# A change to a kernel

A Trainium2 kernel in raw Bass. Each change is traced through the code before it is run; then its result is given, and at the end why.

## The reference

~~~python
import numpy as np
import jax
import jax.numpy as jnp
def _softmax(x, axis=-1):
    return jax.nn.softmax(x, axis=axis)
def _gelu(x):
    return jax.nn.gelu(x, approximate=True)
def _silu(x):
    return jax.nn.silu(x)
def _sigmoid(x):
    return jax.nn.sigmoid(x)
def _layernorm(x, axis=-1, eps=1e-05):
    m = jnp.mean(x, axis=axis, keepdims=True)
    v = jnp.var(x, axis=axis, keepdims=True)
    return (x - m) / jnp.sqrt(v + eps)
def _scatter_add(tgt, idx, src, axis=0):
    return tgt.at[idx].add(src)
def _segment_sum(src, seg, n):
    return jax.ops.segment_sum(src, seg, n)
kernel_name = 'mk_gnn_ffn_d1_gnn_r16_9a5b85'
def setup_inputs(seed: int=0):
    np.random.seed(seed)
    _w = jnp.asarray
    def _rec_inputs():
        import jax
        import jax.numpy as jnp
        _gk = jax.random.key(seed)
        x = -0.0003713 + 1 * jax.random.normal(jax.random.fold_in(_gk, 1), (3125, 256), jnp.float32)
        _s = jax.random.randint(jax.random.fold_in(_gk, 2), (50000,), 0, 3125, jnp.int32)
        _d = jax.random.randint(jax.random.fold_in(_gk, 3), (50000,), 0, 3125, jnp.int32)
        _loop = jnp.arange(3125, dtype=jnp.int32)
        src = jnp.concatenate([_s, _d, _loop])
        dst = jnp.concatenate([_d, _s, _loop])
        _o = jnp.argsort(dst, stable=True)
        src = src[_o]
        dst = dst[_o]
        return (x, src, dst)
    x, src, dst = _rec_inputs()
    def _L0_gnn_setup():
        import jax, jax.numpy as jnp
        import numpy as np
        N_NODES = 3125
        N_EDGES = 50000
        D_IN = 256
        D_HID = 256
        D_OUT = 256
        GAMMA = 0.0
        K_STEPS = 6
        def _spmm(h, src, dst, inv_deg):
            msg = h[src]
            agg = jax.ops.segment_sum(msg, dst, num_segments=h.shape[0])
            return agg * inv_deg[:, None]
        def _linear_diffusion(h, src, dst, gamma=GAMMA, k=K_STEPS):
            n = h.shape[0]
            deg = jax.ops.segment_sum(jnp.ones((src.shape[0],), h.dtype), dst, num_segments=n)
            inv_deg = 1.0 / jnp.clip(deg, 1.0)
            out = h
            term = h
            for i in range(1, k + 1):
                term = (_spmm(term, src, dst, inv_deg) + gamma * term) / float(i)
                out = out + term
            return out
        key = jax.random.key(seed)
        ks = jax.random.split(key, 8)
        h = jax.random.normal(ks[0], (N_NODES, D_IN), dtype=jnp.float32)
        src = jax.random.randint(ks[1], (N_EDGES,), 0, N_NODES, dtype=jnp.int64)
        dst = jax.random.randint(ks[2], (N_EDGES,), 0, N_NODES, dtype=jnp.int64)
        s_in = 1.0 / np.sqrt(D_IN)
        s_hid = 1.0 / np.sqrt(D_HID)
        W_in = jax.random.uniform(ks[3], (D_HID, D_IN), jnp.float32, -s_in, s_in)
        b_in = jax.random.uniform(ks[4], (D_HID,), jnp.float32, -s_in, s_in)
        W_out = jax.random.uniform(ks[5], (D_OUT, D_HID), jnp.float32, -s_hid, s_hid)
        b_out = jax.random.uniform(ks[6], (D_OUT,), jnp.float32, -s_hid, s_hid)
        return {'h': h, 'src': src, 'dst': dst, 'W_in': W_in, 'b_in': b_in, 'W_out': W_out, 'b_out': b_out}
    _L0_gnn_all = _L0_gnn_setup()
    _L0_gnn_in = {k: v for k, v in _L0_gnn_all.items() if k in ('W_in', 'b_in', 'W_out', 'b_out')}
    del _L0_gnn_all
    def _L0_ffn_setup():
        import jax, jax.numpy as jnp
        import numpy as np
        E = 8
        K = 2
        D = 256
        H = 512
        DOUT = 256
        EPS = 1e-05
        key = jax.random.key(seed)
        ks = jax.random.split(key, 9)
        s = 0.02
        return {'x': jax.random.normal(ks[0], (4, 512, D), jnp.float32), 'gamma': 1.0 + 0.05 * jax.random.normal(ks[1], (D,), jnp.float32), 'beta': 0.05 * jax.random.normal(ks[2], (D,), jnp.float32), 'Wr': 0.01 * jax.random.normal(ks[3], (D, E), jnp.float32), 'br': jnp.zeros((E,), jnp.float32), 'W1': s * jax.random.normal(ks[4], (E, D, H), jnp.float32), 'b1': s * jax.random.normal(ks[5], (E, H), jnp.float32), 'W2': s * jax.random.normal(ks[6], (E, H, DOUT), jnp.float32), 'b2': s * jax.random.normal(ks[7], (E, DOUT), jnp.float32)}
    _L0_ffn_all = _L0_ffn_setup()
    _L0_ffn_in = {k: v for k, v in _L0_ffn_all.items() if k in ('gamma', 'beta', 'Wr', 'br', 'W1', 'b1', 'W2', 'b2')}
    del _L0_ffn_all
    return {'x': x, 'src': src, 'dst': dst, 'L0_gnn_W_in': _L0_gnn_in['W_in'], 'L0_gnn_b_in': _L0_gnn_in['b_in'], 'L0_gnn_W_out': _L0_gnn_in['W_out'], 'L0_gnn_b_out': _L0_gnn_in['b_out'], 'L0_ffn_gamma': _L0_ffn_in['gamma'], 'L0_ffn_beta': _L0_ffn_in['beta'], 'L0_ffn_Wr': _L0_ffn_in['Wr'], 'L0_ffn_br': _L0_ffn_in['br'], 'L0_ffn_W1': _L0_ffn_in['W1'], 'L0_ffn_b1': _L0_ffn_in['b1'], 'L0_ffn_W2': _L0_ffn_in['W2'], 'L0_ffn_b2': _L0_ffn_in['b2']}
def reference(x, src, dst, L0_gnn_W_in, L0_gnn_b_in, L0_gnn_W_out, L0_gnn_b_out, L0_ffn_gamma, L0_ffn_beta, L0_ffn_Wr, L0_ffn_br, L0_ffn_W1, L0_ffn_b1, L0_ffn_W2, L0_ffn_b2):
    import jax
    import jax.numpy as jnp
    def _L0_gnn_ref(h, src, dst, W_in, b_in, W_out, b_out):
        import jax, jax.numpy as jnp
        import numpy as np
        N_NODES = 3125
        N_EDGES = 50000
        D_IN = 256
        D_HID = 256
        D_OUT = 256
        GAMMA = 0.0
        K_STEPS = 6
        def _spmm(h, src, dst, inv_deg):
            msg = h[src]
            agg = jax.ops.segment_sum(msg, dst, num_segments=h.shape[0])
            return agg * inv_deg[:, None]
        def _linear_diffusion(h, src, dst, gamma=GAMMA, k=K_STEPS):
            n = h.shape[0]
            deg = jax.ops.segment_sum(jnp.ones((src.shape[0],), h.dtype), dst, num_segments=n)
            inv_deg = 1.0 / jnp.clip(deg, 1.0)
            out = h
            term = h
            for i in range(1, k + 1):
                term = (_spmm(term, src, dst, inv_deg) + gamma * term) / float(i)
                out = out + term
            return out
        x = h @ W_in.T + b_in
        x = jax.nn.silu(x)
        x = _linear_diffusion(x, src, dst)
        x = x @ W_out.T + b_out
        return x
    def _L0_ffn_ref(x, gamma, beta, Wr, br, W1, b1, W2, b2):
        import jax, jax.numpy as jnp
        import numpy as np
        E = 8
        K = 2
        D = 256
        H = 512
        DOUT = 256
        EPS = 1e-05
        mu = jnp.mean(x, axis=-1, keepdims=True)
        var = jnp.mean(jnp.square(x - mu), axis=-1, keepdims=True)
        xn = (x - mu) * jax.lax.rsqrt(var + EPS) * gamma + beta
        logits = jnp.einsum('bsd,de->bse', xn, Wr) + br
        top_vals, top_idx = jax.lax.top_k(logits, K)
        w = jax.nn.softmax(top_vals, axis=-1)
        w_full = jnp.einsum('bsk,bske->bse', w, jax.nn.one_hot(top_idx, E, dtype=w.dtype))
        y = jnp.zeros(x.shape[:-1] + (DOUT,), x.dtype)
        for e in range(E):
            h = jax.nn.gelu(jnp.einsum('bsd,dh->bsh', xn, W1[e]) + b1[e], approximate=False)
            y_e = jnp.einsum('bsh,hd->bsd', h, W2[e]) + b2[e]
            y = y + y_e * w_full[..., e, None]
        return y
    x = x + _L0_gnn_ref(_layernorm(x, axis=-1), src, dst, L0_gnn_W_in, L0_gnn_b_in, L0_gnn_W_out, L0_gnn_b_out)
    x = x + _L0_ffn_ref(_layernorm(x, axis=-1)[None], L0_ffn_gamma, L0_ffn_beta, L0_ffn_Wr, L0_ffn_br, L0_ffn_W1, L0_ffn_b1, L0_ffn_W2, L0_ffn_b2)[0]
    return x
_drawn_inputs = setup_inputs
def setup_inputs(seed=0):
    import zlib
    import numpy as np
    out = dict(_drawn_inputs(seed))
    spreads = {'L0_ffn_br': (0.0, 0.1)}
    factors = {'L0_ffn_gamma': 6.525, 'L0_ffn_beta': 5.26, 'L0_ffn_b1': 8.0, 'L0_ffn_b2': 4.369}
    for name, (base, spread) in spreads.items():
        noise = np.random.default_rng([zlib.crc32(name.encode()), seed]).standard_normal(out[name].shape)
        drawn = base * np.exp(spread * noise) if base else spread * noise
        out[name] = jnp.asarray(drawn.astype(out[name].dtype))
    for name, factor in factors.items():
        out[name] = (out[name] * factor).astype(out[name].dtype)
    return out
~~~

## The kernel

This version passes the check below. Parts that the changes do not touch are left out, as marked.

~~~python
from contextlib import ExitStack
import concourse.bass as bass
from concourse import mybir
F32 = mybir.dt.float32
F16 = mybir.dt.float16
I32 = mybir.dt.int32
I16 = mybir.dt.int16
ALU = mybir.AluOpType
ACT = mybir.ActivationFunctionType
AX = mybir.AxisListType
ROUND = 1.5 * 2.0**23
def gnn_ffn(nc, x, src, dst, edges, W_inT, b_in, W_outT, b_out, gamma, beta, Wr, br, W1, b1, W2, b2, out):
    N, D = x.shape
    E = src.shape[0]
    NP = 125
    T = N // NP
    DK = D // 128
    WIN = 5
# ... lines 19 to 25 left out
    STEPS = 6
# ... lines 27 to 29 left out
    NB = T // WIN
# ... lines 31 to 34 left out
    NE, _, H = W1.shape
    HK = H // 128
    TOP = 2
# ... lines 38 to 40 left out
    FT = (TOP * N + NE * 127) // 128
    TA = 15
    FA = (TOP * TA * NP - NE * 127 + 127) // 128
    FB = FT - FA
# ... lines 45 to 47 left out
    FU = 8
    FR = 4
# ... lines 50 to 52 left out
    HX = 25
    HX_EVERY = 2
    assert N % HX == 0 and T + 1 + HX * HX_EVERY <= 3 * T + 1
    assert FT % FR == 0 and FU < FA - 8
    EU = 5
# ... lines 58 to 67 stand in the diff
    h_dram = nc.dram_tensor("h_dram", (N, D), F32, kind="Internal").ap()
    hx_dram = nc.dram_tensor("hx_dram", (N, D), F32, kind="Internal").ap()
    w16_dram = nc.dram_tensor("w16_dram", (NE * 2 * 128, 2 * WP * D), F16, kind="Internal").ap()
# ... lines 71 to 76 left out
    with ExitStack() as ctx:
        def sb(name, shape, dt):
            return ctx.enter_context(nc.sbuf_tensor(name, shape, dt))
        def sem(name):
            return ctx.enter_context(nc.semaphore(name))
        ADJ = T * T * NP
        REG = 3126
        adj = sb("adj", [128, T * REG], F16)
        v_a = sb("v_a", [128, T * 2 * D], F16)
        v_b = sb("v_b", [128, T * 2 * D], F16)
        ps = ctx.enter_context(nc.psum_tensor("ps", [128, 8, 512], F32))
        def over(buf, at, n, dt, parts=128):
            size = 4 if dt in (F32, I32) else 2
            assert at % size == 0
            v = buf[0:parts, at // 2:at // 2 + n * size // 2]
            return v if dt == F16 else v.bitcast(dt)
        def of_tile(flat, i, u, at, n):
            dt, size = flat.dtype, 2 if flat.dtype == F16 else 4
            tiles = flat.bitcast(mybir.dt.uint8).rearrange("p (i u b) -> p i u b", i=T // WIN, u=WIN)
            group = bass.ds(i, 1) if not isinstance(i, int) else slice(i, i + 1)
# ... lines 97 to 109 left out
        scale = sb("scale", [128, 2], F32)
# ... lines 111 to 182 left out
        x1 = adj[0:NP, :].bitcast(F32).rearrange("p (t r) -> p t r", t=T)[:, :, 0:D]
        XW = 2 * D
# ... lines 185 to 201 left out
        def b2_part(part):
            at = XW // 2 + EW
            return ex32[:, part, at:at + D].rearrange("p a w -> p (a w)")
# ... lines 205 to 212 left out
        fa = taker(v_a)
        ident2 = fa(128, F32)
# ... lines 215 to 226 left out
        gb_max = fa(2, F32)
# ... lines 228 to 232 left out
        sh, ih, g1, g2 = (fa(NE, F32) for _ in range(4))
        b1T = fa(NE * HK, F32)
        b1_top, b1_all = fa(NE, F32), fa(NE, F32)
        tri = fa(NP, F32, NP)
# ... lines 237 to 248 stand in the diff
        xs_r = [xs_f[0:NP, j * 2 * D:(j + 1) * 2 * D] for j in range(WIN)]
        def in_part(part):
            used = [(part * REG + XW) * 2]
# ... lines 252 to 257 left out
        p4, p19, p20, p21, p22, p23 = (in_part(part) for part in (4, 19, 20, 21, 22, 23))
        GA, GB = TOP * TA // CB, TOP * T // CB
        PA, PB = 2 * FA, 2 * FB
        def by_position(take):
            return take(128 * CB, F16, NP).rearrange("p (x c) -> p x c", c=CB)
        oh_pos_a = [by_position(p4), by_position(p4), by_position(p19)]
        oh_pos_b = oh_pos_a[0:2] + [oh_pos_a[2], over(adj, (19 * REG + XW) * 2 + 256 * CB, 128 * CB, F16, NP).rearrange("p (x c) -> p x c", c=CB),
# ... lines 265 to 284 stand in the diff
        h_lo = [fc(H, F16).rearrange("h (b s) -> h b s", b=HK) for _ in range(FR)]
# ... lines 286 to 295 stand in the diff
        node = fe(N, F32, NP).rearrange("e (t p) -> e t p", t=T)
        oh_e = [fe(PARTS[0][1] * NP, F32, NP).rearrange("e (t p) -> e t p", p=NP) for _ in range(EU)]
        rows_e = [fe(D, F32, NP) for _ in range(EU)]
# ... lines 299 to 303 left out
        h_e = fe(T * D, F32, NP).rearrange("p (t f) -> p t f", t=T)
        names = """dst_in w_in_in iotas ident_ok above_ok count_sum count_row_ok count_ok start_ok deg_ok scale_ok
# ... lines 306 to 314 stand in the diff
        x_in = [sem(f"x_in{i}") for i in range(NB)]
        early_out = [sem(f"early_out{r}") for r in range(3)]
# ... lines 317 to 324 stand in the diff
        HALVES = (slice(0, 112), slice(112, NP))
        RB = [0, 1, 2, 0, 1]
        DIGITS_AT, KEYS_AT, FIRST_AT, DEGREES_AT = 3, 3, 5, 4
        ROOTS = ((0, 2 * WIN), (2 * WIN, T))
        PRIOR = [(2, 0), (2, 0), (1, 0), (2, 1), (2, 1)]
        LAST = (STEPS - 1) * T
# ... lines 331 to 333 left out
        def uses(i, u, d):
            w = (u - d) % WIN
            group = i + (u - d - w) // WIN
            return PRIOR[w][0] * group + PRIOR[w][1]
        def need(eng, s, value):
            if not (isinstance(value, int) and value <= 0):
                eng.wait_ge(s, value)
        def loaded(table, most):
            def load(j, eng):
                _, values = nc.values_load_multi_w_load_instructions(
# ... lines 344 to 357 left out
        def rows(flat, w):
            at = w if isinstance(w, int) else None
            return flat[:, slice(at, at + 1) if at is not None else bass.ds(w, 1), :].rearrange("p a f -> p (a f)")
# ... lines 361 to 417 left out
        def _(sp):
# ... lines 419 to 485 left out
            def body(i, u, has):
                m = 5 * i + u
                n = LAST + m
                if has(0):
                    if u == 0:
# ... lines 491 to 496 stand in the diff
                    e, layer = (u - 1) // 2, (u - 1) % 2
                    part = bass.ds(WIN * i - WIN + PARTS_W[e][layer], 1)
                    if u == 1:
                        sp.wait_ge(S["tile_ps"], LAST + 5 * i)
                        for k in range(2):
                            row = b2[bass.ds(2 * i - 2 + k, 1), :].broadcast_to([128, D])
                            sp.dma_start(b2_part(bass.ds(WIN * i - WIN + PARTS_W[k][0], 1)), row).then_inc(S["b2_in"], 16)
                        sp.wait_ge(S["w16_out"], 32 * 2 * NE * 2 + 32)
                    sp.dma_start(w_both(part), w16_v[bass.ds(2 * i - 2 + e, 1), layer:layer + 1, :, :, :].rearrange("a b k n w -> k (a b n w)")
                                 ).then_inc(S["w_in"], 16)
                if has(6):
# ... lines 508 to 528 stand in the diff
            g = nc.gpsimd
            g.iota(iota_g, [[1, N // WIN]], base=0, channel_multiplier=0, allow_small_or_imprecise_dtypes=True)
# ... lines 531 to 535 left out
            g.iota(iota_x, [[1, 128], [0, SL]], base=0, channel_multiplier=0,
                   allow_small_or_imprecise_dtypes=True).then_inc(S["iotas"], 1)
# ... lines 538 to 544 left out
            def sums(n, done):
                part = slice(n * N // HX, (n + 1) * N // HX)
                rows = N // HX
# ... lines 548 to 551 left out
                g.dma_start(hx_dram[part, :], bass.AP(b_out.tensor, 0, [[0, rows], [1, D]]), accum_op=ALU.add).then_inc(S["hx_ok"], 16)
# ... lines 553 to 562 left out
            with pool.If(fast == 0):
# ... lines 564 to 598 left out
                pool.wait_ge(S["hx_ok"], 96 * HX)
            pool.wait_ge(S["term_ok"], 1)
            g.memset(ident2, 0.0)
            g.memset(ident16, 0.0)
            g.memset(ones2, 1.0)
# ... lines 604 to 610 stand in the diff
            g.affine_select(out=ident16, in_=ident16, compare_op=ALU.not_equal, fill=1.0, base=0, pattern=[[-1, 128]], channel_multiplier=1)
            g.affine_select(out=tri, in_=tri, compare_op=ALU.is_gt, fill=0.0, base=0, pattern=[[1, NP]],
                            channel_multiplier=-1).then_inc(S["pool_const"], 1)
            pool.wait_ge(S["f_const"], 80)
            def body(i, u, has):
# ... lines 616 to 618 left out
                if isinstance(i, int) and m == T - 3:
                    pool.wait_ge(S["tile_ps"], LAST + T - 2)
                    g.iota(iota_xc, [[1, 128], [0, CB]], base=0, channel_multiplier=0, allow_small_or_imprecise_dtypes=True)
                    g.iota(chunk16_a.rearrange("p n c -> p (n c)"), [[T, TOP], [1, TA]], base=0, channel_multiplier=0,
                           allow_small_or_imprecise_dtypes=True)
                    g.iota(chunk16, [[CB, T * TOP // CB], [1, CB]], base=0, channel_multiplier=0,
                           allow_small_or_imprecise_dtypes=True).then_inc(S["rt_const"], 1)
                if isinstance(i, int) and m == WIN - 1:
                    pool.wait_ge(S["b1_top_ok"], 1)
                    g.partition_all_reduce(b1_all, b1_top, 128, bass.bass_isa.ReduceOp.max).then_inc(S["b1_all_ok"], 1)
            def add_beta(w, slot):
                pool.wait_ge(S["z_ok"], w + 1)
                g.tensor_tensor(xn2[slot], xn2[slot], be_bc[0:NP, :], ALU.add).then_inc(S["xn2_ok"], 1)
# ... lines 632 to 648 stand in the diff
            add_beta(T - 4, 1)
            gather(3)
# ... lines 651 to 653 left out
            add_beta(T - 2, 3)
            gather(6)
# ... lines 656 to 667 stand in the diff
            for j in range(FA - 8, FT):
                scatter(j)
# ... lines 670 to 672 left out
        def _(act):
# ... lines 674 to 682 left out
            def roots(k):
                t0, t1 = ROOTS[k]
# ... lines 685 to 759 left out
            def step(n0, s, t0, t1):
                raw, _ = w_spare(step_dest(s))
                def tiles(i, pieces):
                    for u in range(WIN):
                        high(n0, s, i, u, u)
                        if pieces and s > 2 and u < WP:
                            act.wait_ge(piece_in[u % 2], 16 * ((s - 1) * NE + (u // 2 + 1)) + 32 * i)
                            act.wait_ge(S["w16_out"], 32 * (i * WP + u + 1) + 32 * NE * 2 * (s - 3))
                            a.activation(w_hi16[:, :], raw[u % 2], ACT.Copy,
                                         scale=sw[:, bass.ds((s - 3) * NE + 2 * i + u // 2, 1)]).then_inc(S["piece_hi"], 1)
# ... lines 770 to 781 left out
            def body(i, u, has):
                m = 5 * i + u
                n = LAST + m
                if isinstance(i, int) and m == WIN:
                    act.wait_ge(S["wsc_ok"], 2)
                if u == WIN - 1 and has(1):
                    act.wait_ge(S["ve_ok"], i + 1)
                    count = WIN - 1 if isinstance(i, int) and i == 0 else WIN
                    a.activation(sd2[:, 0:count], ve2[:, 0:count], ACT.Sqrt).then_inc(S["sd_ok"], 1)
                if has(5):
                    high_rows(m - 5, u, i - 1)
                if has(0):
                    act.wait_ge(S["tile_ps"], n + 1)
                    act.wait_ge(S["h_used"], n + 2)
                    a.activation(t_hi[0:NP, :], ps[0:NP, RB[u], 0:D], ACT.Copy,
                                 scale=cinv[0:NP, STEPS - 1, bass.ds(m, 1)]).then_inc(S["hi_ok"], 1)
# ... lines 798 to 805 stand in the diff
                a.activation(xs_r[slot][:, 0:D], xn2[slot], ACT.Copy, scale=xs_scale[0:NP, 0:1]).then_inc(S["xhi_ok"], 1)
            def transposed_rows(w, k, used, bank=None):
                act.wait_ge(S["xnT_ps"], w + 1)
                need(act, S["lg_ps"], used)
                a.activation(xnT[k], ps[:, 3 + k if bank is None else bank, 0:DK * 128].rearrange("k (b p) -> k b p", b=DK)[:, :, 0:NP], ACT.Copy).then_inc(S["xnT_ok"], 1)
            def by_partition(planes, n, tiles, done):
                act.wait_ge(S["rt_by_c"], done + 1)
                by_p = planes[:, n, 0:tiles, :]
                a.activation(by_p, by_p, ACT.Copy, scale=p_plus1[0:NP, 0:1]).then_inc(S["rt_done"], 1)
            last_step(act, body)
            act.wait_ge(S["ve_ok"], NB + 1)
            a.activation(sd3, ve3, ACT.Sqrt).then_inc(S["sd_ok"], 1)
# ... lines 818 to 822 left out
            def tile(j, e):
# ... lines 824 to 829 left out
                last.then_inc(S["gelu_ok"], 1)
            def between(j):
# ... lines 832 to 839 left out
                if j == 14:
                    by_partition(planes_b, 2, FB, GA + 2)
# ... lines 842 to 850 stand in the diff
                a.activation(xT16[j % XR], ps[:, j % 2, :].bitcast(F16)[:, 0:2 * D].rearrange("k (b s) -> k b s", b=2 * DK),
                             ACT.Copy).then_inc(S["xgT_ok"], 1)
# ... lines 853 to 855 left out
            for j in range(FT):
# ... lines 857 to 860 left out
                between(j)
                if j + 1 == FA:
# ... lines 863 to 879 stand in the diff
            dve.wait_ge(S["dst_in"], 32)
            v.tensor_scalar(key_t[0:NP, :], dst_i32[:, 0:EC].rearrange("p (j g) -> p j g", g=GRAN)[:, :, 0], 1.0 / WIN, 0.5 / WIN - 0.5,
# ... lines 882 to 886 left out
            for j in range(COARSE):
                v.tensor_scalar(above[:, j, :], iota_g[0:NP, :], key[0:NP, j:j + 1], None, ALU.is_gt).then_inc(S["above_ok"], 1)
# ... lines 889 to 900 left out
            def roots(k):
                t0, t1 = ROOTS[k]
# ... lines 903 to 1036 left out
            dve.sem_inc(S["h_used"], 2)
# ... lines 1038 to 1105 left out
            with dve.If(fast == 0):
# ... lines 1107 to 1131 left out
                v.memset(adj[:, :], 0.0)
                v.memset(v_b[:, :], 0.0)
                v.memset(cinv[:, STEPS - 1, :], 0.0)
# ... lines 1135 to 1140 stand in the diff
                v.tensor_reduce(gb_max[:, 0:1], ga_bc, AX.X, ALU.max, apply_absolute_value=True)
                v.tensor_reduce(gb_max[:, 1:2], be_bc, AX.X, ALU.max, apply_absolute_value=True)
                v.drain()
# ... lines 1144 to 1194 left out
                v.tensor_reduce(per_p[:, part, :], both[:, t0:t1, :].rearrange("p t e -> p e t"), AX.X, ALU.add).then_inc(S["cnt_in"], 1)
# ... lines 1196 to 1263 left out
            def places_b():
# ... lines 1265 to 1270 left out
                    v.drain()
                first = s_top.rearrange("p (k t) -> p k t", k=TOP)[:, :, 0:TA]
                v.tensor_tensor(first, first, s_top_a[:, 0:TOP * TA].rearrange("p (k t) -> p k t", k=TOP), ALU.min)
# ... lines 1274 to 1287 stand in the diff
                v.drain()
            def one_plane(planes, n, first, count, oh, chunk):
                def along(row, width):
# ... lines 1291 to 1295 left out
                v.tensor_tensor(by_c, by_p, along(chunk, count), ALU.mult).then_inc(S["rt_by_c"], 1)
            def experts_of(count, ends, first):
# ... lines 1298 to 1307 left out
                v.tensor_scalar(empty[:, 0:count], empty[:, 0:count], ROUND, ROUND, ALU.add, ALU.subtract)
                v.drain()
# ... lines 1310 to 1362 stand in the diff
                v.bn_aggr(mv_t, stats2)
                v.drain()
            def normalise2(w, slot, r):
# ... lines 1366 to 1368 left out
                v.tensor_tensor(xn2[slot], xn2[slot], ga_bc[0:NP, :], ALU.mult).then_inc(S["z_ok"], 1)
            def low_rows(w, slot):
                dve.wait_ge(S["xhi_ok"], w + 1)
                xs = xs_r[slot]
                v.scalar_tensor_tensor(xs[:, D:2 * D], xn2[slot], xs_scale[0:NP, 0:1], xs[:, 0:D],
                                       ALU.mult, ALU.subtract).then_inc(S["xs_ok"], 1)
            def body(i, u, has):
# ... lines 1376 to 1383 left out
                if u == WIN - 1 and has(1):
                    t0, count = (0, WIN - 1) if isinstance(i, int) and i == 0 else (WIN * i - 1, WIN)
                    group = slice(t0, t0 + count) if isinstance(t0, int) else bass.ds(t0, count)
# ... lines 1387 to 1404 left out
                if has(0):
# ... lines 1406 to 1411 left out
                    else:
                        dve.wait_ge(h_in[1], 16 * (2 * ((STEPS - 1) * NB + i) + u // 2 + 1))
                    v.scalar_tensor_tensor(x1[:, bass.ds(m, 1), :].rearrange("p a f -> p (a f)"), t_hi[0:NP, :], scale[0:NP, 1:2],
                                           h_ring[0:NP, u % 2, :], ALU.mult, ALU.add).then_inc(S["h_used"], 1)
# ... lines 1416 to 1420 left out
                if isinstance(i, int) and m == T - 4:
                    second_choice(0, TA - 2)
# ... lines 1423 to 1428 stand in the diff
                    place_a()
# ... lines 1430 to 1435 stand in the diff
            v.tensor_copy(rows(mv2, last), mv_t)
            v.tensor_scalar(ve3, mv_t[:, 1:2], 1 + 1e-5, 1e-5 ** 2, ALU.mult, ALU.add)
# ... lines 1438 to 1440 left out
            dve.wait_ge(S["sd_ok"], NB + 1)
# ... lines 1442 to 1452 left out
            def between(j):
# ... lines 1454 to 1459 left out
                if j == 7:
                    v.drain()
                    first_choice(TA, T)
                if j == 8:
# ... lines 1464 to 1477 stand in the diff
                if j == 13:
                    one_plane(planes_b, 2, FA, FB, oh_pos_b[2], chunk16)
# ... lines 1480 to 1495 stand in the diff
                u, r = j % FU, j % 2
                dve.wait_ge(S["gelu_ok"], j + 1)
# ... lines 1498 to 1523 stand in the diff
            pe.wait_ge(S["iotas"], 1)
            for j in range(COARSE):
# ... lines 1526 to 1709 left out
            def between(j):
# ... lines 1711 to 1714 left out
                if j == 10:
                    pe.wait_ge(S["cnt_in"], 2)
# ... lines 1717 to 1719 left out
                    te.matmul(ps[:, 7, 308:308 + NE], ones2[0:NP, :], per_p[:, 0, :], start=False, stop=True).then_inc(S["cnt_ok"], 1)
                if j == 15:
                    positions(6, 0, planes_b, oh_pos_b, (0, 2), True, False, GA)
                if j == 16:
# ... lines 1724 to 1731 stand in the diff
            pe.wait_ge(S["w_in"], 16 * 2 * NE)
            def transposed(j):
                u, r = j % FU, j % 2
                pe.wait_ge(g_in[u], 16 * (j // FU + 1))
                if 2 <= j < 2 + LAG:
                    pe.wait_ge(S["xgT_ok"], j - 1)
                for b in range(2 * DK):
                    last = te.transpose(ps[:, r, :].bitcast(F16)[:, b * 128:(b + 1) * 128], x_g[u][:, b * 128:(b + 1) * 128], ident16)
                last.then_inc(S["xg_T"], 1)
# ... lines 1741 to 1809 left out
        args.append(nc.dram_tensor(name, a.shape, mybir.dt.from_np(a.dtype), kind="ExternalInput").ap())
# ... lines 1811 to 1816 left out
~~~

## The check

Each version is built for the chip and then run in the instruction-level simulator with its race detector on. The run must end, and the outputs must be finite and agree with the reference within bounds. A version can fail by a data race, a semaphore race, a deadlock, NaN or inf, wrong values, a read of memory that it has not written, or a refusal by the build. The simulator fills memory that was never written with NaN and refuses most reads of bytes that still belong to an earlier tile. The race detector takes semaphore waits and drains, with what follows from them, as order. Queue order serves between TensorE's matmuls and transposes, except in the row-tile case below; on another engine it does not order a compute instruction's write after an earlier compute instruction's read, whatever the distance. It also counts as data races, when nothing orders them, two engines on one PSUM bank and 32-partition quadrant, reads included; two matmuls from different row tiles of one tiling mode into one bank and quadrant; and two Pool instructions in which different Q7 cores both read or both write the same 16 partitions, the cores being counted from each operand's start partition. A wait on an engine's compute instruction covers its earlier compute instructions. Most reads of SBUF or PSUM bytes last written under another tensor's name are refused, padding included.

## Change 1, to the kernel above

~~~diff
--- before.py
+++ after.py
@@ -58,10 +58,9 @@
     PARTS = ((0, (T + 1) // 2), ((T + 1) // 2, T // 2))
     assert EC % EU == 0 and PARTS[0][1] * D <= 7 * 512
     term_dram = nc.dram_tensor("term_dram", (N, D), F32, kind="Internal").ap()
-    xs_dram = nc.dram_tensor("xs_dram", (N, 2 * D), F16, kind="Internal").ap()
-    y_dram = nc.dram_tensor("y_dram", (TOP * N + FT, D), F32, kind="Internal").ap()
+    XS = 2 * D + 16
+    xs_dram = nc.dram_tensor("xs_dram", (N, XS // 2), I32, kind="Internal").ap()
     xs_v = xs_dram.rearrange("(t p) f -> p t f", t=T)
-    y_v = y_dram[0:TOP * N, :].rearrange("(k p t) f -> k p t f", k=TOP, t=T)
     out_v = out.rearrange("(p t) f -> p t f", t=T)
     edge_rows = edges.rearrange("(j g) k -> j (g k)", g=GRAN)
     early_dram = nc.dram_tensor("early_dram", (N, 2 * D), F16, kind="Internal").ap()
@@ -237,12 +236,13 @@
         iota_e8 = fa(NE, F32, NP)
         tile_row, spare_row = fa(FT, F32), fa(FT, F32)
         p_plus1 = fa(1, F32)
-        w_top1, w_top2 = fa(T, F32, NP), fa(T, F32, NP)
+        w_rows = fa(T * (XS - 2 * D), F16, NP).rearrange("p (t f) -> p t f", t=T)
+        w_pair = w_rows.bitcast(F32)
+        w_part, w_slot = fa(FR, F32), fa(FR, F32)
         idx_g, idx_s = fa(FT, I32), fa(FT, I32)
         exp_of, part_of = fa(FT, I32), fa(FT, I32)
-        low_scatters = fa(1, I32, 1)
         oh1, oh2, tmp1, tmp2, both, rank = (fa(T * NE, F32, NP).rearrange("p (t e) -> p t e", t=T) for _ in range(6))
-        m1, m2, n1, ex2, den, swap, w_a, w_b = (fa(T, F32, NP) for _ in range(8))
+        m1, m2, n1, ex2, den = (fa(T, F32, NP) for _ in range(5))
         xn2 = [fa(D, F32, NP) for _ in range(WIN)]
         xnT = [fa(DK * NP, F32).rearrange("k (b p) -> k b p", b=DK) for _ in range(2)]
         xs_f = fa(WIN * 2 * D, F16)
@@ -265,20 +265,19 @@
                                     by_position(p23)]
         planes_a = p19(GA * CB * PA, F16, NP).rearrange("p (n y c) -> p n y c", y=PA, c=CB)
         iota_xc = by_position(p22)
+        is_first, is_second = p22(FT, F32), p22(FT, F32)
         sum_a, sum_b = (p20(T * NE, F32, NP).rearrange("p (t e) -> p t e", t=T) for _ in range(2))
-        s_top, s_top_a, s_all, s_tile, s_pin = (p20(T * TOP, F32, NP) for _ in range(5))
+        s_top, s_top_a, s_tile, s_pin = (p20(T * TOP, F32, NP) for _ in range(4))
         pin16, tile16, chunk16 = (p20(T * TOP, F16, NP).rearrange("p (n c) -> p n c", c=CB) for _ in range(3))
         chunk16_a = p20(TA * TOP, F16, NP).rearrange("p (n c) -> p n c", c=CB)
         per_p = p20(2 * NE, F32, NP).rearrange("p (a e) -> p a e", a=2)
         totals, tiles_a, tiles_b, tiles_c, k_a, k_128, base_128 = (p20(NE, F32) for _ in range(7))
         ends_a = p20(NE + 1, F32)
-        low_top = p20(1, F32, NP)
-        low_end = p20(1, F32, 1)
-        tok_p, tok_c, tok_t, dest, empty, expert = (p21(FB, F32) for _ in range(6))
+        tok_p, tok_c, tok_t, empty, expert = (p21(FB, F32) for _ in range(5))
         le_tiles = p21(FB * NE, F32).rearrange("p (j e) -> p j e", e=NE)
         fc = taker(v_b)
         assert FU == 8
-        x_g = [over(adj, ((9 if u < 4 else 14) * REG + XW) * 2 + u % 4 * 4 * D, 2 * D, F16) for u in range(FU)]
+        x_g = [over(adj, ((9 if u < 4 else 14) * REG + XW) * 2 + u % 4 * 2 * XS, XS, F16) for u in range(FU)]
         xT16 = [fc(2 * D, F16).rearrange("k (b s) -> k b s", b=2 * DK) for _ in range(XR)]
         h_g = [fc(H, F32) for _ in range(2)]
         h_hi = [fc(H, F16).rearrange("h (b s) -> h b s", b=HK) for _ in range(FR)]
@@ -286,10 +285,7 @@
         planes_b = fc(GB * CB * PB, F16, NP).rearrange("p (n y c) -> p n y c", y=PB, c=CB)
         at_y = ((T - 1) * REG + XW) * 2
         y_sb = [over(adj, at_y + r * D * 4, D, F32) for r in range(FR)]
-        assert XW + 2 * WIN * D <= REG
-        Y_PARTS = ((19, 20, 21, 22, 23), (0, 1, 2, 3, 5))
-        y_in = [[over(adj, (Y_PARTS[k][i] * REG + XW) * 2, WIN * D, F32, NP).rearrange("p (t f) -> p t f", t=WIN) for k in range(TOP)]
-                for i in range(NB)]
+        assert XW + 4 * XS <= REG
         fe = taker(adj)
         src_e, dst_i = fe(EC, I32, NP), fe(EC, I32, NP)
         dst_e = fe(EC, F32, NP)
@@ -306,9 +302,9 @@
             early_back early_hi gathered keys_ok keyT_ps keyT_q stats_ok std_ok bound_ok ball_ok xn_ok xT_ps xT_ok h_ps
             silu_ok hw_ps hi_act h_act v_ready oh_ready win_ps win_out tile_ps hi_ok psum_read h_used f_const pool_const bo_mat
             ve_ok sd_ok z_ok xn2_ok xnT_ps xnT_ok lg_ps lg_ok xhi_ok xs_ok piece_used piece_hi w16_out
-            b2_in w_in w_top_ok w_all_ok b1_top_ok b1_all_ok wsc_ok hx_ok ex_in ex_ok cnt_in cnt_ok rt_const rt_by_c rt_done tables_ok tok_ps idx_ok low_in low_ps low_ok
+            b2_in w_in w_top_ok w_all_ok b1_top_ok b1_all_ok wsc_ok hx_ok ex_in ex_ok cnt_in cnt_ok rt_const rt_by_c rt_done tables_ok tok_ps idx_ok wts_ok w_rows_in
             pool_turn cover_sum cover_ps cover_ok term_ok e_const e_in e_col e_oh e_mm e_acc e_read e_term e_rows
-            xg_T xgT_ok ffn_h gelu_ok hs_ok ffn_y y_ok y2_ok comb_ok""".split()
+            xg_T xgT_ok ffn_h gelu_ok hs_ok ffn_y y_ok added""".split()
         S = {n: sem(n) for n in names}
         h_in = [sem(f"h_in{r}") for r in range(2)]
         h_out = [sem(f"h_out{r}") for r in range(3)]
@@ -317,8 +313,6 @@
         xs_out = [sem(f"xs_out{r}") for r in range(WIN)]
         piece_in = [sem(f"piece_in{r}") for r in range(2)]
         g_in = [sem(f"g_in{r}") for r in range(FU)]
-        y_out = [sem(f"y_out{r}") for r in range(FR)]
-        yc_in = [[sem(f"y{k}_in{i}") for i in range(NB)] for k in range(TOP)]
         out_sem = sem("out_sem")
         e_gathered = [sem(f"e_gathered{r}") for r in range(EU)]
         block = ctx.enter_context(nc.Block())
@@ -491,6 +485,8 @@
                         sp.wait_ge(S["h_used"], n + 2)
                     elif u > 1:
                         sp.wait_ge(S["h_used"], n + 1)
+                    if u == 0 and (not isinstance(i, int) or i > 0):
+                        nodes_out(i - 1)
                     sp.dma_start(h_ring[0:NP, u % 2, :],
                                  hx_v[:, bass.ds(m, 1), :].rearrange("p a f -> p (a f)")).then_inc(h_in[u % 2], 16)
                 if has_unit(i, u):
@@ -508,21 +504,22 @@
                     rows_out(m - 6, (u - 6) % WIN)
             def rows_out(w, slot):
                 sp.wait_ge(S["xs_ok"], w + 1)
-                sp.dma_start(rows(xs_v, w), xs_r[slot]).then_inc(xs_out[slot], 16)
+                sp.dma_start(rows(xs_v[:, :, 0:D], w), xs_r[slot].bitcast(I32)).then_inc(xs_out[slot], 16)
+            def nodes_out(i):
+                group = slice(WIN * i, WIN * i + WIN) if isinstance(i, int) else bass.ds(WIN * i, WIN)
+                for part in HALVES:
+                    sp.dma_start(out_v[part, group, :], x1[part, group, :]).then_inc(out_sem, 16)
+            def weights_out(t0, t1, done):
+                sp.wait_ge(S["wts_ok"], done)
+                sp.dma_start(xs_v[:, t0:t1, D:XS // 2], w_rows.bitcast(I32)[:, t0:t1, :]).then_inc(S["w_rows_in"], 16)
             last_step(sp, body)
+            weights_out(0, TA, 1)
+            sp.wait_ge(S["h_used"], LAST + T + 2)
+            nodes_out(NB - 1)
             for w in range(T - 6, T):
                 rows_out(w, w % WIN)
-            sp.wait_ge(S["low_ok"], 1)
-            landed = sp.value_load(low_scatters, min_val=16, max_val=16 * (FT // FR))
-            for r in range(FR):
-                sp.wait_ge(y_out[r], landed)
-            for i in range(NB):
-                for part in HALVES:
-                    sp.dma_start(y_in[i][0][part], y_v[0, part, i * WIN:(i + 1) * WIN, :]).then_inc(yc_in[0][i], 16)
-            for i in range(NB):
-                sp.wait_ge(S["comb_ok"], i + 1)
-                for part in HALVES:
-                    sp.dma_start(out_v[part, i * WIN:(i + 1) * WIN, :], x1[part, i * WIN:(i + 1) * WIN, :]).then_inc(out_sem, 16)
+            weights_out(TA, T, 2)
+            sp.wait_ge(S["added"], 16 * FT)
             sp.wait_ge(out_sem, 32 * NB)
         @block.gpsimd
         def _(pool):
@@ -604,7 +601,7 @@
             g.memset(tri, 1.0)
             g.iota(iota_e8, [[1, NE]], base=-NE, channel_multiplier=0, allow_small_or_imprecise_dtypes=True)
             g.iota(tile_row, [[1, FT]], base=0, channel_multiplier=0, allow_small_or_imprecise_dtypes=True)
-            g.iota(spare_row, [[1, FT]], base=TOP * N, channel_multiplier=0, allow_small_or_imprecise_dtypes=True)
+            g.iota(spare_row, [[0, FT]], base=N, channel_multiplier=1, allow_small_or_imprecise_dtypes=True)
             g.iota(p_plus1, [[0, 1]], base=1, channel_multiplier=1, allow_small_or_imprecise_dtypes=True).then_inc(S["bo_mat"], 1)
             pool.wait_ge(S["bo_mat"], 1)
             g.affine_select(out=ident2, in_=ident2, compare_op=ALU.not_equal, fill=1.0, base=0, pattern=[[-1, 128]], channel_multiplier=1)
@@ -632,17 +629,21 @@
             last_step(pool, body)
             for r in range(WIN):
                 pool.wait_ge(xs_out[r], 16 * (TA // WIN))
+            pool.wait_ge(S["w_rows_in"], 16)
             pool.wait_ge(S["idx_ok"], 1)
             def gather(j):
                 u = j % FU
                 if j >= FU:
                     pool.wait_ge(S["xg_T"], j - FU + 1)
-                g.indirect_dma_start(x_g[u], None, xs_dram[0:TA * NP, :] if j < FA else xs_dram,
+                    pool.wait_ge(S["hs_ok"], j - FU + 1)
+                g.indirect_dma_start(x_g[u].bitcast(I32), None, xs_dram[0:TA * NP, :] if j < FA else xs_dram,
                                      bass.IndirectOffsetOnAxis(ap=idx_g[:, j:j + 1], axis=0)).then_inc(g_in[u], 16)
             def scatter(j):
                 r = j % FR
                 pool.wait_ge(S["y_ok"], j + 1)
-                g.indirect_dma_start(y_dram, bass.IndirectOffsetOnAxis(ap=idx_s[:, j:j + 1], axis=0), y_sb[r], None).then_inc(y_out[r], 16)
+                need(pool, S["added"], 16 * j)
+                g.indirect_dma_start(out, bass.IndirectOffsetOnAxis(ap=idx_s[:, j:j + 1], axis=0), y_sb[r], None,
+                                     bounds_check=N - 1, oob_is_err=False, compute_op=ALU.add).then_inc(S["added"], 16)
             for j in range(3):
                 gather(j)
             add_beta(T - 5, 0)
@@ -656,12 +657,14 @@
             add_beta(T - 1, 4)
             for j in range(7, 10):
                 gather(j)
+            pool.wait_ge(out_sem, 32 * NB)
             for j in range(FA - 8):
                 scatter(j)
                 if j + 10 < FA:
                     gather(j + 10)
             for r in range(WIN):
                 pool.wait_ge(xs_out[r], 16 * NB)
+            pool.wait_ge(S["w_rows_in"], 32)
             pool.wait_ge(S["idx_ok"], 2)
             for j in range(FA, FA + 3):
                 gather(j)
@@ -798,8 +801,13 @@
                 if has(6):
                     transposed_rows(m - 6, twin(u, 6), earlier(m, u, 6))
                 if isinstance(i, int) and m == T - 2:
+                    exponents(0, TA, 1)
                     for c in range(GA):
                         by_partition(planes_a, c, FA, c)
+                    a.activation(gb_max, gb_max, ACT.Sqrt)
+            def exponents(t0, t1, done):
+                act.wait_ge(S["ex_in"], done)
+                a.activation(ex2[:, t0:t1], m2[:, t0:t1], ACT.Exp).then_inc(S["ex_ok"], 1)
             def high_rows(w, slot, stored):
                 act.wait_ge(S["xn2_ok"], w + 1)
                 need(act, xs_out[slot], 16 * stored)
@@ -842,9 +850,8 @@
                     by_partition(planes_b, 3, FB, GA + 3)
                 if j == 15:
                     by_partition(planes_b, 4, FB, GA + 4)
-                if j == FA + 4:
-                    act.wait_ge(S["ex_in"], 1)
-                    a.activation(ex2, m2, ACT.Exp).then_inc(S["ex_ok"], 1)
+                if j == 10:
+                    exponents(TA, T, 2)
             def transposed(j):
                 act.wait_ge(S["xg_T"], j + 1)
                 need(act, S["ffn_h"], j - XR + 1)
@@ -863,17 +870,6 @@
                     act.wait_ge(S["tables_ok"], 2)
                     e_next = experts(j + 1, act)
                 e = e_next
-            for r in range(FR):
-                act.wait_ge(y_out[r], 16 * (FT // FR))
-            for i in range(NB):
-                for part in HALVES:
-                    act.dma_start(y_in[i][1][part], y_v[1, part, i * WIN:(i + 1) * WIN, :]).then_inc(yc_in[1][i], 16)
-            for i in range(NB):
-                act.wait_ge(yc_in[1][i], 32)
-                for t in range(WIN):
-                    n = i * WIN + t
-                    last = a.activation(y_in[i][1][:, t, :], y_in[i][1][:, t, :], ACT.Copy, scale=w_top2[:, n:n + 1])
-                last.then_inc(S["y2_ok"], 1)
         @block.vector
         def _(dve):
             v = nc.vector
@@ -1135,6 +1131,7 @@
                 v.drain()
             v.drain().then_inc(S["term_ok"], 1)
             def scales():
+                v.memset(w_pair, 0.0)
                 dve.wait_ge(S["f_const"], 80)
                 v.tensor_reduce(b1_top, b1T.rearrange("p (e b) -> p e b", e=NE), AX.X, ALU.max, apply_absolute_value=True)
                 v.drain().then_inc(S["b1_top_ok"], 1)
@@ -1274,14 +1271,11 @@
                 v.drain()
             def slots(top, tiles):
                 n = TOP * tiles
-                v.tensor_tensor(s_all[:, 0:tiles], top[:, 0:tiles], top[:, tiles:n], ALU.min)
-                v.tensor_tensor(s_all[:, tiles:n], top[:, 0:tiles], top[:, tiles:n], ALU.max)
-                v.drain()
-                v.tensor_scalar(s_tile[:, 0:n], s_all[:, 0:n], 1.0 / 128, 1.0 / 256 - 0.5, ALU.mult, ALU.add)
+                v.tensor_scalar(s_tile[:, 0:n], top[:, 0:n], 1.0 / 128, 1.0 / 256 - 0.5, ALU.mult, ALU.add)
                 v.drain()
                 v.tensor_scalar(s_tile[:, 0:n], s_tile[:, 0:n], ROUND, ROUND, ALU.add, ALU.subtract)
                 v.drain()
-                v.scalar_tensor_tensor(s_pin[:, 0:n], s_tile[:, 0:n], -128.0, s_all[:, 0:n], ALU.mult, ALU.add)
+                v.scalar_tensor_tensor(s_pin[:, 0:n], s_tile[:, 0:n], -128.0, top[:, 0:n], ALU.mult, ALU.add)
                 v.drain()
                 v.tensor_copy(pin16.rearrange("p n c -> p (n c)")[:, 0:n], s_pin[:, 0:n])
                 v.tensor_copy(tile16.rearrange("p n c -> p (n c)")[:, 0:n], s_tile[:, 0:n])
@@ -1310,53 +1304,33 @@
                 v.scalar_tensor_tensor(part_of[:, first:first + count], empty[:, 0:count], 3.0, expert[:, 0:count], ALU.mult, ALU.add)
                 v.drain().then_inc(S["tables_ok"], 1)
             def rows_of(table, first, count):
-                p_, c_, t_, b_, no = (r[:, 0:count] for r in (tok_p, tok_c, tok_t, dest, empty))
+                p_, c_, t_, no = (r[:, 0:count] for r in (tok_p, tok_c, tok_t, empty))
+                second = is_second[:, first:first + count]
                 v.tensor_scalar(p_, table[:, 0:count], -1.0, 0.0, ALU.add, ALU.max)
                 v.scalar_tensor_tensor(no, table[:, 0:count], 0.0, spare_row[:, first:first + count], ALU.is_equal, ALU.mult)
                 v.tensor_copy(c_, table[:, count:2 * count])
                 v.drain()
-                v.tensor_scalar(b_, c_, float(T), None, ALU.is_ge)
-                v.drain()
-                v.scalar_tensor_tensor(t_, b_, -float(T), c_, ALU.mult, ALU.add)
-                v.scalar_tensor_tensor(b_, b_, float(N), no, ALU.mult, ALU.add)
+                v.tensor_scalar(second, c_, float(T), None, ALU.is_ge)
+                v.tensor_scalar(is_first[:, first:first + count], c_, float(T), None, ALU.is_lt)
+                v.drain()
+                v.scalar_tensor_tensor(t_, second, -float(T), c_, ALU.mult, ALU.add)
                 v.drain()
                 v.scalar_tensor_tensor(idx_g[:, first:first + count], t_, float(NP), p_, ALU.mult, ALU.add)
                 v.scalar_tensor_tensor(p_, p_, float(T), t_, ALU.mult, ALU.add)
                 v.drain()
-                v.tensor_tensor(idx_s[:, first:first + count], p_, b_, ALU.add)
+                v.tensor_tensor(idx_s[:, first:first + count], p_, no, ALU.add)
                 v.drain().then_inc(S["idx_ok"], 1)
-            def low_tile():
-                v.tensor_tensor(swap, s_top[:, 0:T], s_all[:, 0:T], ALU.subtract)
-                v.tensor_reduce(low_top, s_tile[:, 0:T], AX.X, ALU.max)
-                v.drain().then_inc(S["low_in"], 1)
-                v.tensor_scalar(swap, swap, 0.0, None, ALU.is_gt)
-            def low_count():
-                dve.wait_ge(S["low_ps"], 1)
-                v.tensor_reduce(low_end, ps[0:1, 7, 320:320 + NP], AX.X, ALU.max)
-                v.drain()
-                v.tensor_scalar(low_end, low_end, 1.0 / FR, 0.5 / FR - 0.5, ALU.mult, ALU.add)
-                v.drain()
-                v.tensor_scalar(low_end, low_end, ROUND, ROUND, ALU.add, ALU.subtract)
-                v.drain()
-                v.tensor_scalar(low_scatters, low_end, 16.0, 16.0, ALU.mult, ALU.add)
-                v.drain().then_inc(S["low_ok"], 1)
-            def row_weights():
-                dve.wait_ge(S["ex_ok"], 1)
-                v.tensor_scalar(den, ex2, 1.0, None, ALU.add)
-                v.drain()
-                v.reciprocal(w_top1, den)
-                v.drain()
-                v.tensor_tensor(w_top2, ex2, w_top1, ALU.mult)
-                v.drain()
-                v.tensor_tensor(w_a, w_top1, swap, ALU.mult)
-                v.tensor_tensor(w_b, w_top2, swap, ALU.mult)
-                v.drain()
-                v.tensor_tensor(w_top1, w_top1, w_a, ALU.subtract)
-                v.tensor_tensor(w_top2, w_top2, w_b, ALU.subtract)
-                v.drain()
-                v.tensor_tensor(w_top1, w_top1, w_b, ALU.add)
-                v.tensor_tensor(w_top2, w_top2, w_a, ALU.add)
-                v.drain()
+            def margins(t0, t1):
+                v.tensor_tensor(m2[:, t0:t1], m2[:, t0:t1], m1[:, t0:t1], ALU.subtract)
+                v.drain().then_inc(S["ex_in"], 1)
+            def row_weights(t0, t1, done):
+                dve.wait_ge(S["ex_ok"], done)
+                v.tensor_scalar(den[:, t0:t1], ex2[:, t0:t1], 1.0, None, ALU.add)
+                v.drain()
+                v.reciprocal(w_pair[:, t0:t1, 0], den[:, t0:t1])
+                v.drain()
+                v.tensor_tensor(w_pair[:, t0:t1, 1], ex2[:, t0:t1], w_pair[:, t0:t1, 0], ALU.mult)
+                v.drain().then_inc(S["wts_ok"], 1)
             def statistics2(w):
                 v.bn_stats(stats2, rows(x1, w))
                 v.drain()
@@ -1423,6 +1397,7 @@
                 if isinstance(i, int) and m == T - 3:
                     first_choice(TA - 2, TA)
                     second_choice(TA - 2, TA)
+                    margins(0, TA)
                     counts(0, 0, TA)
                     prefix(0, TA)
                 if isinstance(i, int) and m == T - 2:
@@ -1430,6 +1405,7 @@
                     dve.wait_ge(S["rt_const"], 1)
                     for c in range(GA):
                         one_plane(planes_a, c, 0, FA, oh_pos_a[c], chunk16_a)
+                    row_weights(0, TA, 1)
             last_step(dve, body)
             last = T - 1
             statistics2(last)
@@ -1464,14 +1440,14 @@
                     second_choice(TA, T)
                     counts(1, TA, T)
                 if j == 9:
-                    v.tensor_tensor(m2, m2, m1, ALU.subtract)
-                    v.drain().then_inc(S["ex_in"], 1)
+                    margins(TA, T)
                     prefix(TA, T)
                 if j == 10:
                     ends_b.append(place_b())
                     places_b()
                 if j == 11:
                     slots(s_top, T)
+                    row_weights(TA, T, 2)
                 if j == 12:
                     one_plane(planes_b, 0, FA, FB, oh_pos_b[0], chunk16)
                     one_plane(planes_b, 1, FA, FB, oh_pos_b[1], chunk16)
@@ -1480,16 +1456,11 @@
                     one_plane(planes_b, 3, FA, FB, oh_pos_b[3], chunk16)
                 if j == 14:
                     one_plane(planes_b, 4, FA, FB, oh_pos_b[4], chunk16)
-                    low_tile()
                 if j == 15:
                     experts_of(FB, ends_b[0], FA)
                 if j == 16:
                     dve.wait_ge(S["tok_ps"], 2)
                     rows_of(ps[:, 6, 0:PB], FA, FB)
-                if j == 18:
-                    low_count()
-                if j == FA + 8:
-                    row_weights()
             def transposed(j):
                 pass
             def hidden(j, b, e, part):
@@ -1498,26 +1469,24 @@
                 need(dve, S["ffn_y"], j - FR + 1)
                 hh, hl = h_hi[u % FR].rearrange("h b s -> h (b s)"), h_lo[u % FR].rearrange("h b s -> h (b s)")
                 v.tensor_scalar(hh, h_g[r], sh[:, bass.ds(e, 1)], None, ALU.mult)
-                v.drain()
+                weights = x_g[u].bitcast(F32)[:, D:D + 2]
+                v.tensor_scalar(w_part[:, j % FR:j % FR + 1], weights[:, 0:1], is_first[:, j:j + 1], None, ALU.mult)
+                v.drain()
+                v.scalar_tensor_tensor(w_slot[:, j % FR:j % FR + 1], weights[:, 1:2], is_second[:, j:j + 1], w_part[:, j % FR:j % FR + 1],
+                                       ALU.mult, ALU.add)
                 v.scalar_tensor_tensor(hl, h_g[r], sh[:, bass.ds(e, 1)], hh, ALU.mult, ALU.subtract).then_inc(S["hs_ok"], 1)
             def result(j, b, e, part, alone):
                 u, r = j % FU, j % 2
                 dve.wait_ge(S["ffn_y"], j + 1)
-                need(dve, y_out[j % FR], 16 * (j // FR))
-                v.scalar_tensor_tensor(y_sb[u % FR], ps[:, 4 + r, 0:D], g2[:, bass.ds(e, 1)], b2_part(bass.ds(part, 1)),
-                                       ALU.mult, ALU.add).then_inc(S["y_ok"], 1)
+                need(dve, S["added"], 16 * (j - FR + 1))
+                y = y_sb[u % FR]
+                v.scalar_tensor_tensor(y, ps[:, 4 + r, 0:D], g2[:, bass.ds(e, 1)], b2_part(bass.ds(part, 1)),
+                                       ALU.mult, ALU.add)
+                v.drain()
+                v.tensor_scalar(y, y, w_slot[:, j % FR:j % FR + 1], None, ALU.mult).then_inc(S["y_ok"], 1)
             def tables_ready():
                 pass
             ffn_tiles(dve, FT, FA, LAG, (experts, parts), 1, transposed, hidden, result, between, tables_ready)
-            for i in range(NB):
-                dve.wait_ge(yc_in[0][i], 32)
-                for t in range(WIN):
-                    n = i * WIN + t
-                    v.scalar_tensor_tensor(x1[:, n, :], y_in[i][0][:, t, :], w_top1[:, n:n + 1], x1[:, n, :], ALU.mult, ALU.add)
-                dve.wait_ge(S["y2_ok"], i + 1)
-                v.drain()
-                group = x1[:, i * WIN:(i + 1) * WIN, :]
-                v.tensor_tensor(group, group, y_in[i][1], ALU.add).then_inc(S["comb_ok"], 1)
         @block.tensor
         def _(pe):
             te = nc.tensor
@@ -1724,8 +1693,6 @@
                     positions(6, 0, planes_b, oh_pos_b, (2, 4), False, False, GA)
                 if j == 17:
                     positions(6, 0, planes_b, oh_pos_b, (4, 5), False, True, GA).then_inc(S["tok_ps"], 1)
-                    pe.wait_ge(S["low_in"], 1)
-                    te.transpose(ps[0:1, 7, 320:320 + NP], low_top, ident2[0:NP, 0:NP]).then_inc(S["low_ps"], 1)
             def tables_ready():
                 pe.wait_ge(S["tables_ok"], 2)
             pe.wait_ge(S["tables_ok"], 1)
~~~

### Trace

1. Hunks in order.
- Setup: `xs_dram` becomes I32 rows of XS//2 words; `y_dram` and `y_v` go.
- Constants: `w_rows`, `w_pair`, `w_part`, `w_slot` in `v_a`; `w_top1/2`, `swap`, `w_a`, `w_b`, `low_scatters` go.
- `is_first`, `is_second` join part 22; `s_all`, `dest`, `low_*` go.
- `x_g` slots widen to XS; `y_in` goes.
- Semaphores `wts_ok`, `w_rows_in`, `added` replace `low_*`, `y2_ok`, `comb_ok`, `y_out`, `yc_in`.
- SP: `nodes_out`, `weights_out`, new tail.
- Pool: `spare_row`, gather waits, accumulating scatter into `out`.
- ACT: split `exponents`, a Sqrt on `gb_max`, final combine gone.
- DVE: memset of `w_pair`, `slots`, `rows_of`, `margins`, `row_weights`, `hidden`, `result`. PE: low transpose gone.

2. Sizes. D=256, so XS=528 F16 and a row is 264 words. `xs_v[:, :, 0:D]` is 256 words, which equals one `xs_r` slot of 512 F16. `D:XS // 2` is 8 words, which equals one tile of `w_rows` (16 F16). `x_g[u].bitcast(F32)[:, D:D + 2]` is words 256 and 257, the pair at `w_pair[..., 0]` and `[..., 1]`. Words 2 to 7 come from `v.memset(w_pair, 0.0)`, so the stored rows hold no unwritten bytes. The gather is I32 to I32, with no cast.

3. Space for `x_g`: XW + 4*XS = 512 + 2112 = 2624 <= 3126. Starts (9*3126+512)*2 = 57292 and (14*3126+512)*2 = 88552 are multiples of 4, as is the stride 1056. Part 22: CB=10 agrees with GA=3 and GB=5, so `iota_xc` is 2560 bytes, plus 2*56*4 = 448; 5228 are there. `v_a` grows by 832 - 504 = 328 bytes. Its full total of 25600 cannot be formed, since lines 215 to 232 are left out; that risk stays open.

4. Is `out` complete before it is added to? At u=0 SP has passed `sp.wait_ge(S["h_used"], n + 2)`. `h_used` starts at 2 and rises once per x1 tile, so n+2 with n=LAST+m covers tiles 0..m-1. For m=5 that is group 0, which `nodes_out(0)` sends; for m=20 it is group 3. The last group follows `LAST + T + 2`, all 25. Ten DMAs of 16 give 160 = 32*NB, and pool waits `out_sem, 32 * NB` before scatter 0. The DMA page says only the full count means landed, and the full count is awaited.

5. Do two accumulates overlap? The Trainium skill, "DMA: Bandwidth & Descriptors", says an accumulate loses a concurrent write to the same bytes and that indices must be unique in one DMA. `need(pool, S["added"], 16 * j)` holds scatter j until scatters 0..j-1 land. A tile belongs to one expert and a token's two choices are distinct experts, so live rows do not repeat. An empty slot has table 0: p_=0, c_=0, `no` = N + partition, so idx_s lies in 3125..3252, above `bounds_check=N - 1`, and is dropped with `oob_is_err=False`. Its idx_g is 0, a row already written.

6. Does the changed slot order matter? `s_all` swapped the choices to bring low tiles first; now column k*T+t keeps choice k. `chunk16` counts 0..49 and `chunk16_a` gives k*25+t, so `c_ >= T` truly means the second choice. `idx_g = t*125 + p` indexes `(t p)` and `idx_s = p*25 + t` indexes `(p t)` of `out_v`. The weight is w0*is_first + w1*is_second, one of the two. No value error appears.

7. Weight rows before the gathers. FA = 2861//128 = 22 tiles read `xs_dram[0:TA * NP, :]`; pool waits `w_rows_in` 16 first, and 32 before gather 22. Could the second weights DMA meet the wait for 16? SP issues it after `wts_ok` 2, made by DVE at j=11, which needs gathered tiles, so pool had already passed 16. The single semaphore is sound. The second write covers t>=15, disjoint from what FA gathers read.

8. Reuse of `x_g`. DVE reads weights in `hidden`; `hs_ok` sits on the later `hl` instruction, and gather j waits `hs_ok` j-7 as well as `xg_T`. DVE's read follows the gather through `g_in`, PE, ACT and `gelu_ok`. In `hidden`, `w_part` is drained before `w_slot`; `w_slot` is read in `result` after its own drain. Rewriting `w_slot[j % 4]` in `hidden(j+4)` follows that call's drain. How `ffn_tiles` interleaves the two calls is left out, but `h_hi` and `y_sb` rotate over the same four.

9. Deadlock round the pool. Gathers 8 and 9 wait `hs_ok` 1 and 2; `hidden(0)` and `hidden(1)` need no scatter. Middle trip j=6: scatter 6, then gather 16 waits `hs_ok` 9, that is `hidden(8)`; DVE could block earlier only at `result(k)` awaiting scatter k-4 > 6, so k>=11, after `hidden(8)`. Before gather 22 come scatters 0..13; DVE's j=16 work sets `idx_ok` 2, and `result(17)` is the last that scatter 13 releases. Gather 24 waits `hidden(16)`, reachable. The lines choosing later gathers are left out. The final SP wait is 16*56 = 896, one 16 per scatter.

10. Deadlock round the exponents. DVE `margins(0, TA)` at m=T-3 sets `ex_in` 1; ACT at T-2 runs Exp and sets `ex_ok` 1 before the `by_partition` calls; DVE waits for it in `row_weights` after its planes. SP waits `wts_ok` 1 before `rows_out(T-6)`, which `high_rows(T-1)` needs, and ACT meets that after T-2. The second round is DVE j=9, ACT j=10, DVE j=11, `wts_ok` 2. No cycle forms.

11. Is `m2` settled when `margins` rewrites it in place? The body of `second_choice` is left out. `counts` followed it directly and reads its result, so a drain lies at its end or at the start of `counts`. If it is the latter, `margins` overwrites `m2` against the undrained read in `second_choice`. The same adjacency at j=8 and 9 had `counts` between. This stays a possible race on unseen lines.

12. Other placements. The memset of `w_pair` now precedes `f_const`, but it follows the drain that raises `term_ok`, on which pool already writes `v_a`. The Sqrt on `gb_max` is in place; its DVE use is ordered by ACT's `wsc_ok` wait as far as printed. In `result`, `y_sb` awaits `added` 16*(j-3), covering scatter j-4, and the second write follows a drain. `is_first` and `is_second` are drained before `idx_ok`, and `hidden(22)` follows DVE's j=16 call. Removed increments `low_in`, `low_ps` and `comb_ok` have no waiter left.

13. Weighing. No certain fault stands. The possible ones are the `m2` overwrite (a data race) and the space in `v_a`, both on left-out lines. The riskiest new access is the accumulate into `out`, closed by `out_sem` 160 and by `need(pool, S["added"], 16 * j)`. The forecast is a pass, with a data race the leading alternative.

Verdict before the run: it passes the check (chance of passing: 73 in 100).

### Result

The version passed the check. It also gave the right result on a Trainium2 chip.

## Why change 1 passed

A near version produced NaN or inf:

~~~text
NonfiniteError: v_a has 129 nan elements, 0.43%
~~~

From that version to this one:

~~~diff
--- before.py
+++ after.py
@@ -60,5 +60,5 @@
     term_dram = nc.dram_tensor("term_dram", (N, D), F32, kind="Internal").ap()
     XS = 2 * D + 16
-    xs_dram = nc.dram_tensor("xs_dram", (N, XS), F16, kind="Internal").ap()
+    xs_dram = nc.dram_tensor("xs_dram", (N, XS // 2), I32, kind="Internal").ap()
     xs_v = xs_dram.rearrange("(t p) f -> p t f", t=T)
     out_v = out.rearrange("(p t) f -> p t f", t=T)
@@ -505,5 +505,5 @@
             def rows_out(w, slot):
                 sp.wait_ge(S["xs_ok"], w + 1)
-                sp.dma_start(rows(xs_v[:, :, 0:2 * D], w), xs_r[slot]).then_inc(xs_out[slot], 16)
+                sp.dma_start(rows(xs_v[:, :, 0:D], w), xs_r[slot].bitcast(I32)).then_inc(xs_out[slot], 16)
             def nodes_out(i):
                 group = slice(WIN * i, WIN * i + WIN) if isinstance(i, int) else bass.ds(WIN * i, WIN)
@@ -512,5 +512,5 @@
             def weights_out(t0, t1, done):
                 sp.wait_ge(S["wts_ok"], done)
-                sp.dma_start(xs_v[:, t0:t1, 2 * D:XS], w_rows[:, t0:t1, :]).then_inc(S["w_rows_in"], 16)
+                sp.dma_start(xs_v[:, t0:t1, D:XS // 2], w_rows.bitcast(I32)[:, t0:t1, :]).then_inc(S["w_rows_in"], 16)
             last_step(sp, body)
             weights_out(0, TA, 1)
@@ -637,5 +637,5 @@
                     pool.wait_ge(S["xg_T"], j - FU + 1)
                     pool.wait_ge(S["hs_ok"], j - FU + 1)
-                g.indirect_dma_start(x_g[u], None, xs_dram[0:TA * NP, :] if j < FA else xs_dram,
+                g.indirect_dma_start(x_g[u].bitcast(I32), None, xs_dram[0:TA * NP, :] if j < FA else xs_dram,
                                      bass.IndirectOffsetOnAxis(ap=idx_g[:, j:j + 1], axis=0)).then_inc(g_in[u], 16)
             def scatter(j):
~~~

The place most likely to break is the fp32 weight pair appended to each F16 row. `w_rows` is declared F16, while `w_pair` puts two fp32 values in each row of 16 halves. The upper half of a weight no greater than 1 never has its five F16 exponent bits all set. The lower half holds arbitrary mantissa bits and can read as an F16 NaN.

The near version sent `w_rows[:, t0:t1, :]` as F16. `weights_out(0, TA, 1)` reads 15 × 125 × 16 = 30000 halves, and 129 of them are 0.43%, exactly the message. Of those halves 3750 are lower halves; one in 32 bit patterns has all exponent bits set, about 117 expected. The message names only `v_a`, not the instruction, but this DMA is the only printed read of `w_rows` as F16.

The passing lines move the same bytes as integers: `w_rows.bitcast(I32)` into the I32 `xs_dram`, and `x_g[u].bitcast(I32)` on the gather. DVE takes the pair back through `x_g[u].bitcast(F32)`, and PE's transposes stop at column 512, so nothing printed reads the weights as F16. The deciding rule, that an operand is tested for finiteness in the dtype under which the instruction reads it, is read off this message and the pass of the I32 view of the same bytes; the skill pages state none.

The trace in hindsight. The forecast was right. Steps 4 and 5 carried most of it: `out_sem` 160 before the first accumulate, and `added` keeping the scatters apart. Step 2 saw that both ends of the gather are I32 but took that only as the absence of a cast; it never asked what the halves look like as F16, the fault the near version met. Steps 3, 8, 9, 11 and 12 rested partly on left-out lines. The pass settles, for the checker, the space in `v_a`, the possible `m2` race, the interleaving in `ffn_tiles` and the gather order. The right result on a Trainium2 chip supports the accumulating scatter there.

To carry over. When fp32 values are packed into rows declared F16, check the dtype under which every DMA and engine reads those bytes; carrying the row as I32 and viewing it as F32 only at its use kept this checker from seeing mantissa bits as NaN.
